# A change to a kernel

A Trainium2 kernel in Tile for eight cores. Each change is traced through the code before it is run; then its result is given, and at the end why.

## The inputs

From the reference program:

~~~python
kernel_name = 'mk_seq_postln_d1_jaxref_r8_f17f9a'
~~~

The reference program's inputs, by name, type and shape, before any split over the cores:

~~~text
L0_attn_x: bfloat16 [1, 1024, 512]
L0_attn_wq: bfloat16 [512, 4096]
L0_attn_wk: bfloat16 [512, 1024]
L0_attn_wv: bfloat16 [512, 1024]
L0_attn_wo: bfloat16 [4096, 512]
L0_ffn_ln_w: bfloat16 [512]
L0_ffn_gate_w: bfloat16 [1792, 512]
L0_ffn_up_w: bfloat16 [1792, 512]
L0_ffn_down_w: bfloat16 [512, 1792]
~~~

## The kernel

This version passes the check below.

~~~python
import numpy as np
import ml_dtypes
import concourse.bass as bass
from concourse import mybir
BF = mybir.dt.bfloat16
F32 = mybir.dt.float32
ALU = mybir.AluOpType
ACTF = mybir.ActivationFunctionType
ET = mybir.EngineType
T, HID, HD, NH = 1024, 512, 128, 4
GROUPS = [list(range(8))]
IT = 112
RMS_EPS = 1e-5
LN_EPS = 1e-5
SCALE = float(1.0 / np.sqrt(HD))
T0 = (5, 0)
NT = (3, 5)
M = (48, 80)
def input_shard_spec():
    c = ("core_a", "core_b", "hbm")
    return {
        "L0_attn_wq": (None, c),
        "L0_attn_wk": (None, c),
        "L0_attn_wv": (None, c),
        "L0_attn_wo": (c, None),
        "L0_ffn_gate_w": (c, None),
        "L0_ffn_up_w": (c, None),
        "L0_ffn_down_w": (None, c),
    }
def _rope_tables():
    THETA, FACTOR, HI_FF, LO_FF, ORIG_MAX = (500000.0, 8.0, 4.0, 1.0, 1024)
    inv = 1.0 / THETA ** (np.arange(0, HD, 2, dtype=np.float64) / HD)
    wavelen = 2.0 * np.pi / inv
    low_wl = ORIG_MAX / LO_FF
    high_wl = ORIG_MAX / HI_FF
    smooth = (ORIG_MAX / wavelen - LO_FF) / (HI_FF - LO_FF)
    scaled = np.where(wavelen > low_wl, inv / FACTOR, inv)
    mid = (wavelen <= low_wl) & (wavelen >= high_wl)
    scaled = np.where(mid, (1 - smooth) * inv / FACTOR + smooth * inv, scaled)
    inv = scaled.astype(np.float32)
    pos = np.arange(T, dtype=np.float32)
    fr = pos[:, None] * inv[None, :]
    emb = np.concatenate([fr, fr], axis=-1)
    return np.cos(emb).T.copy(), np.sin(emb).T.copy()
def _sel():
    sel = np.zeros((128, 5, 80), np.float32)
    for p in range(128):
        for t in range(5):
            sel[p, t, 16 * t + p % 16] = 1.0
    return sel.reshape(128, 400).astype(ml_dtypes.bfloat16)
def kernel(tc, ins, outs):
    nc = tc.nc
    out = outs[0]
    x = ins["L0_attn_x"]
    cos_np, sin_np = _rope_tables()
    sin_np[64:128] *= -1.0
    tab = nc.inline_tensor(
        np.concatenate([cos_np, sin_np], axis=1).astype(ml_dtypes.bfloat16), name="ropetab"
    )
    cst = nc.inline_tensor(_sel(), name="constmats")
    with (
        tc.sbuf_pool(name="w", bufs=1) as wp,
        tc.sbuf_pool(name="pt", bufs=4) as pp,
        tc.sbuf_pool(name="tmp", bufs=2) as tp,
        tc.psum_pool(name="ps_s", bufs=2) as ps_s,
        tc.psum_pool(name="ps_o", bufs=2) as ps_o,
        tc.psum_pool(name="ps_m", bufs=2) as ps_m,
    ):
        warm = wp.tile([128, 512], BF, name="warm")
        nc.vector.memset(warm[:], 0.0)
        warm2 = wp.tile([128, 1], BF, name="warm2")
        ident_t = wp.tile([128, 128], BF, name="ident")
        ident = ident_t[:]
        mask_t = wp.tile([128, 128], BF, name="mask")
        mask = mask_t[:]
        sel = wp.tile([128, 5, 80], BF, name="sel")
        x_sb = wp.tile([128, 8, HID], BF, name="x_sb")
        wq = wp.tile([128, 4, 512], BF, name="wq")
        wk = wp.tile([128, 4, 128], BF, name="wk")
        wv = wp.tile([128, 4, 128], BF, name="wv")
        wo = wp.tile([128, 4, 512], BF, name="wo")
        tabs = wp.tile([128, 2, T], BF, name="tabs")
        gw = wp.tile([IT, 2, HID], BF, name="gw")
        uw = wp.tile([IT, 2, HID], BF, name="uw")
        dw = wp.tile([128, 4, 2 * IT], BF, name="dw")
        lnw = wp.tile([128, 4], BF, name="lnw")
        xres = [wp.tile([M[c], HID], BF, name=f"xres{c}") for c in range(2)]
        nc.gpsimd.memset(ident, 1.0)
        nc.gpsimd.affine_select(
            ident, ident, pattern=[[1, 128]], compare_op=ALU.is_equal, fill=0.0, base=0, channel_multiplier=-1
        )
        nc.gpsimd.memset(mask, 1.0)
        nc.gpsimd.affine_select(
            mask, mask, pattern=[[1, 128]], compare_op=ALU.is_ge, fill=0.0, base=0, channel_multiplier=-1
        )
        slab = wp.tile([128, 2816], BF, name="slab")
        wall = wp.tile([128, 8, 2816], BF, name="wall")
        pieces = (((0, 1), (2,)), ((0, 1, 2, 3, 4),))
        send = [[wp.tile([128, len(p), HID], BF, name=f"send{c}{i}") for i, p in enumerate(pieces[c])] for c in (0, 1)]
        recv = [[wp.tile([128, len(p), HID], BF, name=f"recv{c}{i}") for i, p in enumerate(pieces[c])] for c in (0, 1)]
        res = [wp.tile([M[c], HID], BF, name=f"res{c}") for c in range(2)]
        gat = [wp.tile([M[c], 8, HID], BF, name=f"gat{c}") for c in range(2)]
        mhalf = wp.tile([80, 1], F32, name="mhalf")
        nc.gpsimd.memset(mhalf[:], -0.5)
        v1 = wp.tile([128, 8, 129], BF, name="v1")
        nc.gpsimd.memset(v1[:, :, 128:129], 1.0)
        nc.gpsimd.memset(slab[64:128, 1792:2816], 0.0)
        xT = wp.tile([128, 4, T], BF, name="xT")
        kq = wp.tile([128, 1 + NH, T], BF, name="kq")
        aT = [wp.tile([128, NH, 128 * NT[c]], BF, name=f"aT{c}") for c in range(2)]
        with (
            tc.collective(
                replica_groups=GROUPS,
                shared_outs=[wall[:], gat[0][:], gat[1][:]] + [r[:] for rc in recv for r in rc],
                sems=6,
            ) as cc,
            tc.manual_schedule(engines={ET.PE, ET.SP}),
        ):
            xv = x[0].rearrange("(t p) h -> p t h", p=128)
            tabv = tab[:, :].rearrange("p (c t) -> p c t", c=2)
            def load_x(eng, t, n=1):
                eng.dma_start(out=x_sb[:, t : t + n, :], in_=xv[:, t : t + n, :])
            load_x(nc.sync, 0)
            load_x(nc.scalar, 1)
            load_x(nc.sync, 2)
            load_x(nc.scalar, 3)
            nc.sync.dma_start(out=wk[:], in_=ins["L0_attn_wk"].rearrange("(p k) n -> p k n", p=128))
            nc.scalar.dma_start(out=wq[:], in_=ins["L0_attn_wq"].rearrange("(p k) n -> p k n", p=128))
            nc.sync.dma_start(out=tabs[:, :, 0:512], in_=tabv[:, :, 0:512])
            load_x(nc.sync, 4, 2)
            load_x(nc.sync, 6, 2)
            nc.sync.dma_start(out=wv[:], in_=ins["L0_attn_wv"].rearrange("(p k) n -> p k n", p=128))
            nc.sync.dma_start(out=tabs[:, :, 512:1024], in_=tabv[:, :, 512:1024])
            def load_gu():
                nc.sync.dma_start(out=lnw[:], in_=ins["L0_ffn_ln_w"].rearrange("(k p) -> p k", p=128))
                nc.sync.dma_start(out=gw[:], in_=ins["L0_ffn_gate_w"].rearrange("(k p) n -> p k n", p=IT))
                nc.sync.dma_start(out=uw[:], in_=ins["L0_ffn_up_w"].rearrange("(k p) n -> p k n", p=IT))
            def load_dw():
                nc.sync.dma_start(out=dw[:], in_=ins["L0_ffn_down_w"].rearrange("(k p) n -> p k n", p=128))
            def load_rest():
                nc.sync.dma_start(out=wo[:], in_=ins["L0_attn_wo"].rearrange("(k p) n -> p k n", p=128))
                nc.sync.dma_start(out=sel[:], in_=cst[:, :].rearrange("p (t m) -> p t m", t=5))
                pid = nc.sync.partition_id()
                xr = x[0].rearrange("(m r) h -> m r h", r=8)
                for c in (1, 0):
                    nc.sync.dma_start(
                        out=xres[c][:],
                        in_=xr[16 * T0[c] : 16 * T0[c] + M[c], bass.ds(pid, 1), :].rearrange("m r h -> m (r h)"),
                    )
            nc.scalar.activation(warm2[:], warm[:, 0:1], ACTF.Exp)
            pw = ps_m.tile([128, 512], F32, name="psm")
            for _ in range(7):
                nc.tensor.matmul(pw[:], warm[:, 0:128], warm[:], start=True, stop=True)
            def xtr(t):
                pool, name = ((ps_o, "pso"), (ps_m, "psm"))[t % 2]
                pt = pool.tile([128, 4, 128], BF, name=name)
                for k in range(4):
                    nc.tensor.transpose(pt[:, k, :], x_sb[:, t, k : HID : 4], ident)
                if t % 2 == 0:
                    nc.vector.tensor_copy(xT[:, :, bass.ts(t, 128)], pt[:])
                else:
                    nc.scalar.copy(xT[:, :, bass.ts(t, 128)], pt[:])
            def proj_rope(i, half, dma=True):
                ps = ps_s.tile([128, 2, 512], F32, name="pss")
                for b in range(2):
                    ii, hf = (i + b, half) if half is not None else (i, b)
                    for k in range(4):
                        w = wk[:, k, :] if ii == 0 else wq[:, k, 128 * ii - 128 : 128 * ii]
                        nc.tensor.matmul(ps[:, b, :], w, xT[:, k, bass.ts(hf, 512)], start=k == 0, stop=k == 3)
                if half is not None:
                    dst = kq[:, i : i + 2, bass.ts(half, 512)]
                    cos, sin = (
                        tabs[:, a, bass.ts(half, 512)].unsqueeze(1).to_broadcast([128, 2, 512]) for a in range(2)
                    )
                else:
                    dst = kq[:, i, :].rearrange("p (b t) -> p b t", b=2)
                    cos, sin = (tabs[:, a, :].rearrange("p (b t) -> p b t", b=2) for a in range(2))
                raw = tp.tile([128, 2, 512], BF, name="raw")
                t1 = tp.tile([128, 2, 512], BF, name="t1")
                t2 = tp.tile([128, 2, 512], BF, name="t2")
                if dma:
                    nc.scalar.copy(raw[:], ps[:])
                    u = tp.tile([128, 2, 512], BF, name="u")
                    nc.vector.tensor_mul(u[:], raw[:], sin)
                    nc.sync.dma_start(out=t2[0:64], in_=u[64:128])
                    nc.sync.dma_start(out=t2[64:128], in_=u[0:64])
                    nc.gpsimd.tensor_mul(t1[:], raw[:], cos)
                    nc.vector.tensor_add(dst, t1[:], t2[:])
                else:
                    for b in range(2):
                        nc.scalar.copy(raw[:, b], ps[:, b])
                        nc.vector.tensor_mul(t2[0:64, b], raw[64:128, b], sin[64:128, b])
                        nc.vector.tensor_mul(t2[64:128, b], raw[0:64, b], sin[0:64, b])
                        nc.vector.tensor_mul(t1[:, b], raw[:, b], cos[:, b])
                        nc.vector.tensor_add(dst[:, b], t1[:, b], t2[:, b])
            def vproj(g):
                pv = ps_m.tile([128, 4, 128], F32, name="psm")
                for t in range(4):
                    for k in range(4):
                        nc.tensor.matmul(
                            pv[:, t, :], xT[:, k, bass.ts(4 * g + t, 128)], wv[:, k, :], start=k == 0, stop=k == 3
                        )
                nc.scalar.copy(v1[:, 4 * g : 4 * g + 4, 0:128], pv[:])
            def slab_gu(wi, wt):
                pt = ps_m.tile([128, 4, 2, IT], BF, name="psm")
                for k in range(4):
                    for i in range(2):
                        nc.tensor.transpose(pt[:, k, i, :], wt[:, i, bass.ts(k, 128)], ident[0:IT, 0:IT])
                nc.vector.tensor_mul(
                    slab[:, 896 * wi : 896 * wi + 896].rearrange("p (k i) -> p k i", k=4),
                    pt[:].rearrange("p k a b -> p k (a b)"),
                    lnw[:].unsqueeze(2).to_broadcast([128, 4, 2 * IT]),
                )
            def slab_d():
                pt = ps_m.tile([IT, 2, 512], BF, name="psm")
                for i in range(2):
                    for k in range(4):
                        nc.tensor.transpose(pt[:, i, bass.ts(k, 128)], dw[:, k, bass.ts(i, IT)], ident)
                nc.scalar.copy(slab[0:IT, 1792:2816], pt[:].rearrange("p a b -> p (a b)"))
                inc = cc.remote_dma_broadcast_einops(
                    wall[:], slab[:], remote_sem=cc.sems[0], repeat="R p c -> S p R c"
                )
                cc.wait_inc(cc.sems[0], inc, acquire=[wall[:]])
            PLAN = {
                1: (
                    ([(0, 0, 0, 0, 4), (1, 0, 1, 1, 3)], (0, 4, 2)),
                    (
                        [(0, 0, 2, 2, 2), (0, 2, 3, 3, 1), (0, 3, 0, 4, 1)]
                        + [(1, 0, 4, 4, 1), (1, 1, 1, 4, 1), (1, 2, 2, 4, 1), (1, 3, 3, 4, 1)],
                        (0, 2, 3),
                    ),
                ),
                0: (
                    ([(0, 0, 0, 5, 3), (1, 0, 1, 5, 3)], None),
                    ([(0, 0, 2, 5, 3), (1, 0, 3, 5, 3)], None),
                    ([(0, 0, 4, 5, 3), (1, 0, 5, 5, 3)], (3, 1, 1)),
                    ([(0, 0, 6, 6, 2), (0, 2, 7, 7, 1)], (0, 2, 2)),
                ),
            }
            st = {}
            def s_group(c, h, g):
                if g == 0:
                    st[c, h] = dict(P=pp.tile([128, 2816], BF, name="P"), at={}, tot=0)
                d = st[c, h]
                blocks, diag = PLAN[c][g]
                ps = ps_s.tile([128, 2, 512], F32, name="pss")
                n0 = sum(b[4] for b in blocks if b[0] == 0)
                n1 = sum(b[4] for b in blocks if b[0] == 1)
                for bank, o, j, t, n in blocks:
                    nc.tensor.matmul(
                        ps[:, bank, 128 * o : 128 * (o + n)], kq[:, 0, bass.ts(j, 128)],
                        kq[:, 1 + h, 128 * t : 128 * (t + n)], start=True, stop=True,
                    )
                    for i in range(n):
                        d["at"][j, t + i] = d["tot"] + 128 * (n0 * bank + o + i)
                dst = d["P"][:, d["tot"] : d["tot"] + 128 * (n0 + n1)]
                if n0 == n1:
                    dst, src = dst.rearrange("p (b q) -> p b q", b=2), ps[:, :, 0 : 128 * n0]
                else:
                    src = ps[:].rearrange("p a b -> p (a b)")[:, 0 : 128 * (n0 + n1)]
                nc.scalar.activation(dst, src, ACTF.Exp, scale=SCALE)
                if diag:
                    o, step, n = diag
                    o = d["tot"] + 128 * o
                    blk = d["P"][:, o : o + 128 * step * n].rearrange("p (b q) -> p b q", b=n)[:, :, 0:128]
                    nc.vector.tensor_mul(blk, blk, mask.unsqueeze(1).to_broadcast([128, n, 128]))
                d["tot"] += 128 * (n0 + n1)
            def av(c, h, ts):
                d = st[c, h]
                if "an" not in d:
                    d["an"] = pp.tile([128, 5, 128], BF, name="an")
                n, t0 = len(ts), ts[0]
                po = ps_o.tile([128, 3, 129], F32, name="pso")
                for i, ti in enumerate(ts):
                    t = T0[c] + ti
                    for j in range(t + 1):
                        o = d["at"][j, t]
                        nc.tensor.matmul(po[:, i, :], d["P"][:, o : o + 128], v1[:, j, :], start=j == 0, stop=j == t)
                rl = tp.tile([128, 3], F32, name="rl")
                nc.vector.reciprocal(rl[:, 0:n], po[:, 0:n, 128])
                nc.vector.tensor_mul(
                    d["an"][:, t0 : t0 + n, :], po[:, 0:n, 0:128], rl[:, 0:n].unsqueeze(2).to_broadcast([128, n, 128])
                )
            def tr(c, h, ts):
                pt = ps_m.tile([128, 5, 128], BF, name="psm")
                n = len(ts)
                for i, t in enumerate(ts):
                    nc.tensor.transpose(pt[:, i, :], st[c, h]["an"][:, t, :], ident)
                nc.vector.tensor_copy(
                    aT[c][:, h, 128 * ts[0] : 128 * (ts[0] + n)], pt[:, 0:n, :].rearrange("p a b -> p (a b)")
                )
            def oproj(c, t):
                po = ps_m.tile([128, 512], F32, name="psm")
                for h in range(NH):
                    nc.tensor.matmul(
                        po[:], aT[c][:, h, bass.ts(t, 128)], wo[:, h, :], start=h == 0, stop=h == NH - 1
                    )
                i = [t in p for p in pieces[c]].index(True)
                dst = send[c][i][:, t - pieces[c][i][0], :]
                if c == 0 and t == 2:
                    nc.vector.tensor_copy(dst[:, 0:256], po[:, 0:256])
                    nc.scalar.copy(dst[:, 256:512], po[:, 256:512])
                elif t % 2 == 0:
                    nc.vector.tensor_copy(dst, po[:])
                else:
                    nc.scalar.copy(dst, po[:])
                if t == pieces[c][i][-1]:
                    sem = cc.sems[1 + (2 if c == 1 else i)]
                    inc = cc.remote_dma_broadcast_einops(
                        recv[c][i][:].rearrange("p t h -> p (t h)"),
                        send[c][i][:].rearrange("p t h -> p (t h)"),
                        remote_sem=sem,
                        rearrange="R (a S) c -> S (R a) c",
                    )
                    cc.wait_inc(sem, inc, acquire=[recv[c][i][:]])
            def ln(halves, m, dsts):
                s6 = tp.tile([80, 2, 6], F32, name="s6")
                for i in range(2):
                    nc.vector.bn_stats(s6[0:m, i], halves[i])
                mv = tp.tile([80, 2], F32, name="mv")
                nc.vector.bn_aggr(mv[0:m], s6[0:m])
                for dst, rms in dsts:
                    vv = tp.tile([80, 1], F32, name=f"vv{rms}")
                    if rms:
                        nc.vector.tensor_scalar(
                            vv[0:m], mv[0:m, 1:2], 1.0 + RMS_EPS, LN_EPS * RMS_EPS, op0=ALU.mult, op1=ALU.add
                        )
                    else:
                        nc.vector.tensor_scalar_add(vv[0:m], mv[0:m, 1:2], LN_EPS)
                    rs = tp.tile([80, 1], F32, name=f"rs{rms}")
                    nc.gpsimd.tensor_tensor(rs[0:m], vv[0:m], mhalf[0:m], op=ALU.pow)
                    nb = tp.tile([80, 1], F32, name=f"nb{rms}")
                    nc.vector.scalar_tensor_tensor(
                        nb[0:m], rs[0:m], -1.0, mv[0:m, 0:1], op0=ALU.mult, op1=ALU.mult
                    )
                    nc.scalar.activation(
                        dst[:, 256:512], halves[1], ACTF.Identity, scale=rs[0:m], bias=nb[0:m]
                    )
                    nc.vector.tensor_scalar(
                        dst[:, 0:256], halves[0], mv[0:m, 0:1], rs[0:m], op0=ALU.subtract, op1=ALU.mult
                    )
            fs = [{}, {}]
            def ysum(c):
                m = M[c]
                halves = []
                for i in range(2):
                    py_t = ps_o.tile([128, 256], F32, name="pso")
                    py, cs = py_t[0:m, :], bass.ts(i, 256)
                    halves.append(py)
                    nc.tensor.matmul(py, ident[0:m, 0:m], xres[c][:, cs], start=True, stop=False)
                    for k, p in enumerate(pieces[c]):
                        for b, t in enumerate(p):
                            nc.tensor.matmul(
                                py, sel[:, t, 0:m], recv[c][k][:, b, cs], start=False, stop=t == NT[c] - 1
                            )
                nx = tp.tile([80, HID], BF, name="nx")
                z = tp.tile([80, HID], BF, name="z")
                ln(halves, m, [(nx[0:m], 1), (z[0:m], 0)])
                fs[c].update(nx=nx, z=z)
            def nxtr(c):
                m = M[c]
                pt = ps_m.tile([128, 4, 128], BF, name="psm")
                for k in range(4):
                    nc.tensor.transpose(pt[:, k, 0:m], fs[c]["nx"][0:m, bass.ts(k, 128)], ident[0:m, 0:m])
                nxT = tp.tile([128, 4, 80], BF, name="nxT")
                nc.vector.tensor_copy(nxT[:, :, 0:m], pt[:, :, 0:m])
                fs[c]["nxT"] = nxT
                fs[c]["hT"] = tp.tile([128, 16, 80], BF, name="hT")
            def gateup(c, q):
                m = M[c]
                nxT, hT = fs[c]["nxT"], fs[c]["hT"]
                if c == 1:
                    pg_t = ps_s.tile([128, 2, 512], F32, name="pss")
                    pg = pg_t[:, :, 0 : 4 * m]
                else:
                    if q % 2 == 0:
                        fs[c]["pg"] = ps_s.tile([128, 2, 512], F32, name="pss")
                    pg = fs[c]["pg"][:, q % 2, 0 : 8 * m].rearrange("p (w n) -> p w n", w=2)
                for i in range(4):
                    r, ii = (4 * q + i) // 2, i % 2
                    for w in range(2):
                        for k in range(4):
                            o = 896 * w + k * 224 + ii * IT
                            nc.tensor.matmul(
                                pg[:, w, i * m : i * m + m], wall[:, r, o : o + 128], nxT[:, k, 0:m],
                                start=k == 0, stop=k == 3,
                            )
                g, u = pg[0:IT, 0, :], pg[0:IT, 1, :]
                th = tp.tile([IT, 320], F32, name="th")
                nc.scalar.activation(th[:, 0 : 4 * m], g, ACTF.Tanh, scale=0.5)
                nc.vector.scalar_tensor_tensor(
                    th[:, 0 : 4 * m], th[:, 0 : 4 * m], 1.0, g, op0=ALU.add, op1=ALU.mult
                )
                nc.vector.scalar_tensor_tensor(
                    hT[0:IT, 4 * q : 4 * q + 4, 0:m],
                    th[:, 0 : 4 * m].rearrange("p (a b) -> p a b", a=4),
                    0.5,
                    u.rearrange("p (a b) -> p a b", a=4),
                    op0=ALU.mult, op1=ALU.mult,
                )
            def down(c, q):
                m = M[c]
                if q == 0:
                    fs[c]["pd"] = ps_m.tile([128, 4, 128], F32, name="psm")
                pd = fs[c]["pd"]
                for i in range(4 * q, 4 * q + 4):
                    for hc in range(4):
                        o = 1792 + 512 * (i % 2) + 128 * hc
                        nc.tensor.matmul(
                            pd[:, hc, 0:m], wall[0:IT, i // 2, o : o + 128], fs[c]["hT"][0:IT, i, 0:m],
                            start=i == 0 and hc == 0, stop=i == 15 and hc == 3, skip_group_check=True,
                        )
                if q == 3:
                    yT = tp.tile([128, 4, 80], BF, name="yT")
                    nc.vector.tensor_copy(yT[:, :, 0:m], pd[:, :, 0:m])
                    fs[c]["yT"] = yT
            def back(c):
                m = M[c]
                pool, name = ((ps_o, "pso"), (ps_m, "psm"))[c]
                halves = []
                for i in range(2):
                    pf_t = pool.tile([128, 256], F32, name=name)
                    pf = pf_t[0:m, :]
                    halves.append(pf)
                    nc.tensor.matmul(
                        pf, ident[0:m, 0:m], fs[c]["z"][0:m, bass.ts(i, 256)], start=True, stop=False,
                        skip_group_check=True,
                    )
                    for b in range(2):
                        nc.tensor.matmul(
                            pf[:, bass.ts(b, 128)], fs[c]["yT"][:, 2 * i + b, 0:m], ident, start=False, stop=b == 1,
                            skip_group_check=True,
                        )
                ln(halves, m, [(res[c][:], 0)])
                inc = cc.remote_dma_broadcast_einops(
                    gat[c][:], res[c][:], remote_sem=cc.sems[4 + c], repeat="R p c -> S p R c"
                )
                cc.wait_inc(cc.sems[4 + c], inc, acquire=[gat[c][:]])
                ov = out[0].rearrange("(m r) h -> m r h", r=8)
                nc.sync.dma_start(out=ov[16 * T0[c] : 16 * T0[c] + m], in_=gat[c][:])
            for t in range(4):
                xtr(t)
            proj_rope(0, 0, dma=False)
            proj_rope(2, 0, dma=False)
            load_gu()
            load_dw()
            for t in range(4, 8):
                xtr(t)
            vproj(0)
            proj_rope(4, None)
            s_group(1, 0, 0)
            load_rest()
            proj_rope(0, 1)
            s_group(1, 1, 0)
            proj_rope(2, 1)
            vproj(1)
            s_group(1, 2, 0)
            slab_gu(0, gw)
            slab_gu(1, uw)
            s_group(1, 3, 0)
            slab_d()
            av(1, 0, (0, 1))
            av(1, 1, (0, 1))
            s_group(1, 0, 1)
            av(1, 2, (0, 1))
            s_group(1, 1, 1)
            av(1, 0, (2, 3, 4))
            av(1, 3, (0, 1))
            s_group(1, 2, 1)
            av(1, 1, (2, 3, 4))
            tr(1, 0, range(5))
            s_group(1, 3, 1)
            av(1, 2, (2, 3, 4))
            tr(1, 1, range(5))
            s_group(0, 0, 0)
            av(1, 3, (2, 3, 4))
            tr(1, 2, range(5))
            s_group(0, 0, 1)
            s_group(0, 0, 2)
            tr(1, 3, range(5))
            oproj(1, 0)
            s_group(0, 0, 3)
            oproj(1, 1)
            for h in range(NH):
                for g in range(4):
                    if h < NH - 1:
                        s_group(0, h + 1, g)
                    if h == 0 and g < 3:
                        oproj(1, g + 2)
                    if g == 1 and h > 0:
                        tr(0, h - 1, range(3))
                    if h == 3 and g == 0:
                        ysum(1)
                    if g == 1:
                        av(0, h, (0, 1))
                    if g == 3:
                        av(0, h, (2,))
            tr(0, 3, (0, 1))
            nxtr(1)
            oproj(0, 0)
            oproj(0, 1)
            tr(0, 3, (2,))
            oproj(0, 2)
            for q in range(4):
                gateup(1, q)
            ysum(0)
            for q in range(4):
                down(1, q)
            back(1)
            nxtr(0)
            for q in range(4):
                gateup(0, q)
            for q in range(4):
                down(0, q)
            back(0)
~~~

## The check

Each version is built for the chip and then run in the instruction-level simulator with its race detector on. The run must end, and the outputs must be finite and agree with the reference within bounds. A version can fail by a data race, a semaphore race, a deadlock, NaN or inf, wrong values, a read of memory that it has not written, or a refusal by the build. The simulator fills memory that was never written with NaN and refuses most reads of bytes that still belong to an earlier tile. Tile gives a tile its slot at its first write; tiles of one tag take their slots in the order in which the code first writes them, while other ready work may be reordered; a deadlock over slots is found when the kernel is built. The race detector takes semaphore waits and drains, with what follows from them, as order. Queue order serves between TensorE's matmuls and transposes, except in the row-tile case below; on another engine it does not order a compute instruction's write after an earlier compute instruction's read, whatever the distance. It also counts as data races, when nothing orders them, two engines on one PSUM bank and 32-partition quadrant, reads included; two matmuls from different row tiles of one tiling mode into one bank and quadrant; and two Pool instructions in which different Q7 cores both read or both write the same 16 partitions, the cores being counted from each operand's start partition. A wait on an engine's compute instruction covers its earlier compute instructions. Most reads of SBUF or PSUM bytes last written under another tensor's name are refused, padding included.

## Change 1, to the kernel above

~~~diff
--- before.py
+++ after.py
@@ -152,21 +152,29 @@
             for _ in range(7):
                 nc.tensor.matmul(pw[:], warm[:, 0:128], warm[:], start=True, stop=True)
             def xtr(t):
-                pool, name = ((ps_o, "pso"), (ps_m, "psm"))[t % 2]
+                pool, name = ((ps_s, "pss"), (ps_m, "psm"), (ps_s, "pss"), (ps_o, "pso"))[t // 2]
                 pt = pool.tile([128, 4, 128], BF, name=name)
                 for k in range(4):
                     nc.tensor.transpose(pt[:, k, :], x_sb[:, t, k : HID : 4], ident)
-                if t % 2 == 0:
+                if t in (0, 2):
                     nc.vector.tensor_copy(xT[:, :, bass.ts(t, 128)], pt[:])
                 else:
                     nc.scalar.copy(xT[:, :, bass.ts(t, 128)], pt[:])
             def proj_rope(i, half, dma=True):
-                ps = ps_s.tile([128, 2, 512], F32, name="pss")
+                if dma:
+                    ps = ps_s.tile([128, 2, 512], F32, name="pss")
+                    pb = [ps[:, b, :] for b in range(2)]
+                else:
+                    pool, name = ((ps_o, "pso"), (ps_m, "psm"))[i // 2]
+                    pb = []
+                    for b in range(2):
+                        p1 = pool.tile([128, 512], F32, name=name)
+                        pb.append(p1[:])
                 for b in range(2):
                     ii, hf = (i + b, half) if half is not None else (i, b)
                     for k in range(4):
                         w = wk[:, k, :] if ii == 0 else wq[:, k, 128 * ii - 128 : 128 * ii]
-                        nc.tensor.matmul(ps[:, b, :], w, xT[:, k, bass.ts(hf, 512)], start=k == 0, stop=k == 3)
+                        nc.tensor.matmul(pb[b], w, xT[:, k, bass.ts(hf, 512)], start=k == 0, stop=k == 3)
                 if half is not None:
                     dst = kq[:, i : i + 2, bass.ts(half, 512)]
                     cos, sin = (
@@ -188,7 +196,7 @@
                     nc.vector.tensor_add(dst, t1[:], t2[:])
                 else:
                     for b in range(2):
-                        nc.scalar.copy(raw[:, b], ps[:, b])
+                        nc.scalar.copy(raw[:, b], pb[b])
                         nc.vector.tensor_mul(t2[0:64, b], raw[64:128, b], sin[64:128, b])
                         nc.vector.tensor_mul(t2[64:128, b], raw[0:64, b], sin[0:64, b])
                         nc.vector.tensor_mul(t1[:, b], raw[:, b], cos[:, b])
@@ -206,17 +214,16 @@
                 for k in range(4):
                     for i in range(2):
                         nc.tensor.transpose(pt[:, k, i, :], wt[:, i, bass.ts(k, 128)], ident[0:IT, 0:IT])
-                nc.vector.tensor_mul(
-                    slab[:, 896 * wi : 896 * wi + 896].rearrange("p (k i) -> p k i", k=4),
-                    pt[:].rearrange("p k a b -> p k (a b)"),
-                    lnw[:].unsqueeze(2).to_broadcast([128, 4, 2 * IT]),
+                nc.vector.tensor_copy(
+                    slab[:, 896 * wi : 896 * wi + 896], pt[:].rearrange("p k a b -> p (k a b)")
                 )
             def slab_d():
                 pt = ps_m.tile([IT, 2, 512], BF, name="psm")
                 for i in range(2):
                     for k in range(4):
                         nc.tensor.transpose(pt[:, i, bass.ts(k, 128)], dw[:, k, bass.ts(i, IT)], ident)
-                nc.scalar.copy(slab[0:IT, 1792:2816], pt[:].rearrange("p a b -> p (a b)"))
+                nc.vector.tensor_copy(slab[0:IT, 1792:2816], pt[:].rearrange("p a b -> p (a b)"))
+            def gather_w():
                 inc = cc.remote_dma_broadcast_einops(
                     wall[:], slab[:], remote_sem=cc.sems[0], repeat="R p c -> S p R c"
                 )
@@ -342,11 +349,16 @@
             fs = [{}, {}]
             def ysum(c):
                 m = M[c]
-                halves = []
+                if c == 1:
+                    py_t = ps_s.tile([128, 2, 512], F32, name="pss")
+                    halves = [py_t[0:m, i, 0:256] for i in range(2)]
+                else:
+                    halves = []
+                    for i in range(2):
+                        py_t = ps_o.tile([128, 256], F32, name="pso")
+                        halves.append(py_t[0:m, :])
                 for i in range(2):
-                    py_t = ps_o.tile([128, 256], F32, name="pso")
-                    py, cs = py_t[0:m, :], bass.ts(i, 256)
-                    halves.append(py)
+                    py, cs = halves[i], bass.ts(i, 256)
                     nc.tensor.matmul(py, ident[0:m, 0:m], xres[c][:, cs], start=True, stop=False)
                     for k, p in enumerate(pieces[c]):
                         for b, t in enumerate(p):
@@ -363,7 +375,9 @@
                 for k in range(4):
                     nc.tensor.transpose(pt[:, k, 0:m], fs[c]["nx"][0:m, bass.ts(k, 128)], ident[0:m, 0:m])
                 nxT = tp.tile([128, 4, 80], BF, name="nxT")
-                nc.vector.tensor_copy(nxT[:, :, 0:m], pt[:, :, 0:m])
+                nc.vector.tensor_mul(
+                    nxT[:, :, 0:m], pt[:, :, 0:m], lnw[:].unsqueeze(2).to_broadcast([128, 4, m])
+                )
                 fs[c]["nxT"] = nxT
                 fs[c]["hT"] = tp.tile([128, 16, 80], BF, name="hT")
             def gateup(c, q):
@@ -373,9 +387,9 @@
                     pg_t = ps_s.tile([128, 2, 512], F32, name="pss")
                     pg = pg_t[:, :, 0 : 4 * m]
                 else:
-                    if q % 2 == 0:
-                        fs[c]["pg"] = ps_s.tile([128, 2, 512], F32, name="pss")
-                    pg = fs[c]["pg"][:, q % 2, 0 : 8 * m].rearrange("p (w n) -> p w n", w=2)
+                    pool, name = ((ps_s, "pss"), (ps_o, "pso"))[q // 2]
+                    pg_t = pool.tile([128, 2, 192], F32, name=name)
+                    pg = pg_t[:]
                 for i in range(4):
                     r, ii = (4 * q + i) // 2, i % 2
                     for w in range(2):
@@ -447,18 +461,19 @@
             for t in range(4, 8):
                 xtr(t)
             vproj(0)
-            proj_rope(4, None)
+            slab_gu(0, gw)
+            slab_gu(1, uw)
             s_group(1, 0, 0)
             load_rest()
+            proj_rope(4, None)
+            slab_d()
+            s_group(1, 1, 0)
             proj_rope(0, 1)
-            s_group(1, 1, 0)
+            s_group(1, 2, 0)
             proj_rope(2, 1)
             vproj(1)
-            s_group(1, 2, 0)
-            slab_gu(0, gw)
-            slab_gu(1, uw)
+            gather_w()
             s_group(1, 3, 0)
-            slab_d()
             av(1, 0, (0, 1))
             av(1, 1, (0, 1))
             s_group(1, 0, 1)
~~~

### Trace

1. Hunks in order.
 - `xtr`: pool by `t // 2` (pss, psm, pss, pso); DVE evacuates t=0,2 and ACT the rest.
 - `proj_rope`: with `dma=False`, two one-bank tiles from pso (i=0) or psm (i=2); with `dma=True`, the old pss tile behind a list `pb`.
 - The raw copy reads `pb[b]`.
 - `slab_gu`: plain copy, without `lnw`.
 - `slab_d`: DVE evacuation; the broadcast moves into `gather_w`.
 - `ysum`: for c=1, one pss tile with halves in its two banks; c=0 keeps two pso tiles.
 - `nxtr`: evacuation multiplies by `lnw`.
 - `gateup`: for c=0, a `[128, 2, 192]` F32 tile per q, in pss (q 0,1) or pso (q 2,3).
 - Call order: the slab work is earlier, `proj_rope(4, None)` later, `gather_w()` after `vproj(1)`.

2. PSUM space. pss remains 2 x 4096 B, which is 4 banks. pso's largest tile becomes 512 x 4 = 2048 B, still one bank, so 2 banks. psm takes 2 banks, with `[IT, 2, 512]` BF and `[128, 512]` F32 both at 2048 B. The total is 8 banks of 2 KiB, which is what the Trainium skill gives per partition. It fits.

3. `xtr` slots, first trips. `pw` holds psm slot 0 and has only TensorE writers. t=0 and t=1 take the two pss slots. t=2 takes psm slot 1; t=3 takes slot 0 after `pw`, TensorE behind TensorE. Then `proj_rope(0, 0, dma=False)` takes both pso slots, first written in order b=0, b=1. `proj_rope(2, 0, dma=False)` takes both psm slots once the copies of t=2 (DVE) and t=3 (ACT) finish. Its own matmuls already need those copies through `xT[:, k, bass.ts(hf, 512)]`. t=4,5 take pss after the copies of t=0,1; t=6,7 take pso after the raw copies of projection 0. Every wait points to an earlier PE instruction or its evacuation, so there is no cycle here.

4. Does the `dma=False` path still use an undefined `ps`? Its only reads are `pb[b]` in the matmul and in `nc.scalar.copy(raw[:, b], pb[b])`. The name `ps` appears only in `nc.scalar.copy(raw[:], ps[:])`, under `if dma:`. Shapes are `[128, 512]` on both sides. Each b has its own bank, so ACT reading b=0 while PE fills b=1 cannot collide. Closed.

5. `slab_gu` layout. `pt` is `[128, 4, 2, 112]` BF, filled completely by 8 transposes of even width 112. Flattening as `(k a b)` gives k*224 + i*112 + b, and `gateup` reads `o = 896 * w + k * 224 + ii * IT`. These agree. The DVE copy has one PSUM input and an SBUF output of 896 elements, which is legal.

6. Where does `lnw` go? Formerly slab[p,k,i] = w[i, 128k+p] * lnw[p,k]. Now nxT[p,k,m] = nx[m, 128k+p] * lnw[p,k]; the contraction runs over p and k, so the sum is algebraically the same. `lnw` comes by `"(k p) -> p k"`, so its indices match `bass.ts(k, 128)` in the transposes. The broadcast `[128, 4, m]` matches `nxT[:, :, 0:m]`. Rounding moves from weight products to activation products, both bf16. Only `pt` is in PSUM, which respects the one-PSUM-input limit for VectorE. `z`, the residual branch, is not scaled, as before. Closed.

7. `slab_d` and the memset. Gpsimd zeroes `slab[64:128, 1792:2816]`, then DVE writes `slab[0:IT, 1792:2816]`. Partitions 64..111 overlap; Tile tracks this write-after-write, and changing ACT to DVE leaves it tracked. Rows 112..127 stay zero. The last gate read, 896+672+112+128 = 1808, runs 16 columns into that area, all of it initialised.

8. `gather_w`. It is called once, after both `slab_gu` calls and `slab_d`, so the send reads a fully written slab under Tile's dependencies. `cc.sems[0]` has one send and one `wait_inc` as before, with `acquire=[wall[:]]`; the first reader of `wall` is `gateup(1, 0)`, far later. It is still the first broadcast in the code, before `cc.sems[3]` in `oproj(1, 4)`. The engine that carries the wait is not printed; on any of them the preceding slab work depends on nothing after it. Local weight loads supply that work, so no core needs another core's later progress before sending.

9. Reordered scores. `s_group(1, 0, 0)` needs kq index 0 and 1, half 0, written by `proj_rope(0, 0)`. `s_group(1, 1, 0)` and `s_group(1, 2, 0)` need index 2 and 3, half 0, written by `proj_rope(2, 0)`. Their blocks are j=0,t 0..3 and j=1,t 1..3, nothing above token 512. `s_group(1, 3, 0)` needs index 4, written by `proj_rope(4, None)`, now still before it. `s_group(1, 0, 1)` touches t=4 and comes after `proj_rope(0, 1)` and `proj_rope(2, 1)`. `vproj(1)` precedes the first `av` with j=4. No read precedes its writer.

10. SP order. `load_gu` and `load_dw` stand before `load_rest`, and the rope DMAs now stand behind `load_rest`, whose loads wait on no computation. Then `t2[0:64]` from `u[64:128]` for projections 4, 0, 2, in PE's order. The tags raw, t1, t2 and u are first written in that same order, and an older slot is freed by its `tensor_add`. No SP entry waits on a later SP entry.

11. `ysum(1)`, PSUM. Tile `[128, 2, 512]` F32 puts half 0 in one bank and half 1 in the next. Each bank has one `start=True` and a closed group, so one start does not clear another's bits. In `ln`, DVE reads half 0 while ACT reads half 1: different banks. DVE's `bn_stats` of half 1 precedes ACT's read of it through mv, vv, rs. Thus no collision.

12. pss slots at `ysum(1)`, h=3, g=0. All `s_group` calls ended with h=2; two slots turn over through their Exp reads. `ysum(1)` takes one, and `gateup(1, 0)` to `gateup(1, 3)` alternate, the later ones waiting for `ln` to finish with the halves. That `ln` needs `recv[1]`, sent by `oproj(1, 4)` earlier. No circle forms.

13. `gateup(0, q)`. 4*m = 192, so `pg[:, w, i*48 : i*48+48]` fills 0..191 of each w. Both w share a 1536 B span of one bank; each group runs k=0..3 to its end before the next `start`, and cleared bits leave data intact. ACT reads `g` first; DVE's first read takes `th`, so it follows ACT. PE's next q is in another slot and thus another bank: q=0,1 pss, q=2,3 pso. The pso pair waits for `ysum(0)`'s halves, read by its own `ln`, which is independent of `gateup(0, 2)`. `back(0)` then takes pso after the q=2,3 reads, which `down(0)` needs anyway. Shapes `u.rearrange("p (a b) -> p a b", a=4)` give b=48, matching `hT[..., 0:m]`.

14. Unwritten reads: evacuations read `pt[:, :, 0:m]`, 256 columns of each `ysum` half, and 112 rows of 192 columns of `pg`, each written under its own tile. Nothing is read from padding.

15. Weighing: no fault followed from any step. The riskiest new access is the pair of `ysum(1)` halves inside one tile, read by two engines; `py_t[0:m, i, 0:256]` with 512 F32 per i places them in separate banks. The remaining doubt is the unprinted engine of the collective wait. The forecast is a pass.

Verdict before the run: it passes the check (chance of passing: 88 in 100).

### Result

The version passed the check.

## Why change 1 passed

A near version was refused by the build:

~~~text
ValueError: I-259 (InstTensorCopy): ins[0], tensor 'pss_254', is in PSUM, which the Pool engine (nc.gpsimd) cannot read or write, and the compiler refuses it. Issue this instruction on nc.vector or nc.scalar, or give it a tensor in SBUF
~~~

From that version to this one:

~~~diff
--- before.py
+++ after.py
@@ -159,6 +159,4 @@
                 if t in (0, 2):
                     nc.vector.tensor_copy(xT[:, :, bass.ts(t, 128)], pt[:])
-                elif t in (4, 6):
-                    nc.gpsimd.tensor_copy(xT[:, :, bass.ts(t, 128)], pt[:])
                 else:
                     nc.scalar.copy(xT[:, :, bass.ts(t, 128)], pt[:])
@@ -217,5 +215,5 @@
                     for i in range(2):
                         nc.tensor.transpose(pt[:, k, i, :], wt[:, i, bass.ts(k, 128)], ident[0:IT, 0:IT])
-                nc.gpsimd.tensor_copy(
+                nc.vector.tensor_copy(
                     slab[:, 896 * wi : 896 * wi + 896], pt[:].rearrange("p k a b -> p (k a b)")
                 )
@@ -225,5 +223,5 @@
                     for k in range(4):
                         nc.tensor.transpose(pt[:, i, bass.ts(k, 128)], dw[:, k, bass.ts(i, IT)], ident)
-                nc.gpsimd.tensor_copy(slab[0:IT, 1792:2816], pt[:].rearrange("p a b -> p (a b)"))
+                nc.vector.tensor_copy(slab[0:IT, 1792:2816], pt[:].rearrange("p a b -> p (a b)"))
             def gather_w():
                 inc = cc.remote_dma_broadcast_einops(
~~~

The place where this rebalancing could most easily have broken is the engine that empties the transposes. The change moves `xtr` tiles between `pss`, `psm` and `pso` and gives the copies of t=4, t=6 and `slab_d` new engines, and every one of those sources is in PSUM. The passing lines are `nc.scalar.copy(xT[:, :, bass.ts(t, 128)], pt[:])` for t=4 and t=6, and `nc.vector.tensor_copy` in `slab_gu` and `slab_d`.

The near version put `nc.gpsimd.tensor_copy` in all three places. Its message names `pss_254` and an InstTensorCopy. With `t // 2` choosing the pool, only t=4 among the Pool copies reads the `pss` tag: t=6 reads `pso` and both slab functions read `psm`. So t=4's copy is the named instruction. The other four Pool copies, `slab_gu` being called twice, have the same illegal operand; their refusal was not run separately.

The rule, in the message and in the Trainium skill's PSUM page, is that GpSimd cannot read or write PSUM. ScalarE and VectorE can.

The remaining risks also close: `ysum(1)` puts its halves in different banks, `[128, 2, 512]` in F32 being 2048 B per half. The weight `lnw`, dropped from the slab, returns in `nxtr` with the same `k` and partition indices. The simulator's pass says nothing about a chip run.

The trace in hindsight. The forecast was right. Step 1 put the `xtr` copies on DVE and ACT, which excludes the fault that the near version's message names, but did not ask whether those engines may read PSUM. Step 5 found the `slab_gu` copy on DVE legal, and step 7 recorded `slab_d` on DVE; step 11 closed the `ysum(1)` banks.

Step 4 is false in "The name `ps` appears only in": it is also assigned and sliced into `pb`, both under `if dma:`. Step 10 is false in "an older slot is freed by its `tensor_add`" for two of the four tags: `raw` is last read by the multiplies and `u` by the two DMAs. Step 7's "last gate read" is the last up read, since the term 896 is w=1; its end at 1808 is right.

Step 8 rested on an unprinted engine for the wait; by default `cc.wait_inc` executes nothing and holds no engine, and later users of `wall` wait. The pass settles the trace's remaining doubt for the simulator.

To carry over. When a change moves PSUM evacuations between engines to balance load, check the memory of each source operand for each branch: `nc.gpsimd` cannot take a PSUM tile, whatever the pool tag.
